# A change to a kernel

A Trainium2 kernel in raw Bass. Each change is traced through the code before it is run; then its result is given, and at the end why.

## The inputs

The reference program's inputs, by name, type and shape:

~~~text
x: float32 [2, 512, 128]
cond_1024: float32 [2, 128]
L0_cond_wi: float32 [128, 128]
L0_cond_ni: float32 [128]
L0_cond_wf: float32 [128, 128]
L0_cond_nf: float32 [128]
L0_cond_wg: float32 [128, 128]
L0_cond_ng: float32 [128]
L0_cond_wo: float32 [128, 128]
L0_cond_no_: float32 [128]
L0_cond_gn: float32 [128]
L0_cond_wm1: float32 [1024, 128]
L0_cond_nm1: float32 [128]
L0_cond_wm2: float32 [128, 512]
L0_cond_nm2: float32 [512]
L0_cond_wa0: float32 [128, 128]
L0_cond_na0: float32 [128]
L0_cond_wa1: float32 [1152, 128]
L0_cond_na1: float32 [128]
L0_cond_wa2: float32 [128, 576]
L0_cond_na2: float32 [576]
L0_cond_wa3: float32 [768, 128]
L0_cond_ba3: float32 [768]
L0_cond_na3: float32 [128]
L0_cond_wr: float32 [768]
L0_cond_wa4: float32 [768, 768]
L0_cond_ba4: float32 [768]
L0_cond_na4: float32 [768]
L1_cond_Wqkv: float32 [128, 384]
L1_cond_Wproj: float32 [128, 128]
L1_cond_bproj: float32 [128]
L1_cond_W1: float32 [128, 512]
L1_cond_b1: float32 [512]
L1_cond_W2: float32 [512, 128]
L1_cond_b2: float32 [128]
L1_cond_g1: float32 [128]
L1_cond_be1: float32 [128]
L1_cond_g2: float32 [128]
L1_cond_be2: float32 [128]
L1_cond_Wada: float32 [128, 768]
L1_cond_bada: float32 [768]
~~~

## The kernel

This version passes the check below. Parts that the changes do not touch are left out, as marked.

~~~python
from contextlib import ExitStack
import numpy as np
import concourse.bass as bass
import concourse.mybir as mybir
FP32 = mybir.dt.float32
BF16 = mybir.dt.bfloat16
ALU = mybir.AluOpType
ACT = mybir.ActivationFunctionType
AX = mybir.AxisListType
P = 128
B = 2
L = 512
D = 128
NT = L // P
H = 16
HD = D // H
MLP = 4 * D
ADA = 576
ADAC = -(-ADA // P)
OUT6 = 6 * D
OC = OUT6 // P
MAGIC = 12582912.0
CLIP = 1e-5
BIG = -1e30
def _spans(*items):
    at, out = 0, {}
    for name, width in items:
        out[name] = (at, at + width)
        at += width
    return out, at
CW, CW_N = _spans(("wa0", D), ("wa1", 2 * ADA), ("wa2", ADAC * D), ("wa3", OUT6))
MW, MW_N = _spans(("wi", D), ("wf", D), ("wg", D), ("wo", D), ("wm1", 2 * MLP), ("wm2", MLP))
LW, LW_N = _spans(("Wada", OUT6), ("Wqkv", 3 * D), ("Wproj", D), ("W1", MLP), ("W2", MLP))
CR, CR_N = _spans(("c", D), ("na0", D), ("na1", D), ("na2", ADAC * P), ("na3", D), ("ba3", OUT6),
                  ("wr", OUT6), ("na4", OUT6), ("sel", 2 * P))
BR, BR_N = _spans(("ni", D), ("nf", D), ("ng", D), ("gn", D), ("no", D), ("nm1", D), ("nm2", MLP),
                  ("ba4", OUT6))
CC, CC_N = _spans(("cT", B), ("g", 2), ("be", 2), ("b1", 4), ("bada", 4))
R1, R1_N = _spans(("bproj", D), ("b2", D), ("bgate", 2 * D))
KC, KC_N = _spans(("ident", P), ("maskQ", P), ("maskK", P))
MAIN = ["wi", "wf", "wg", "wo", "wm1", "wm2"]
WCOL = {n: i for i, n in enumerate(["wa0", "wa1", "wa2", "wa3", "wi", "wf", "wg", "wo", "wm1", "wm2", "wa4"])}
WCOUNT = {"wa0": D * D, "wa1": 2 * ADA * D, "wa2": D * ADA, "wa3": OUT6 * D, "wi": D * D, "wf": D * D,
          "wg": D * D, "wo": D * D, "wm1": 2 * MLP * D, "wm2": D * MLP, "wa4": OUT6 * OUT6}
Q_PART = [0, 0, 1, 1, 0, 2]
K_PART = [0, 1, 0, 1, 2, 0]
SROWS = HD * len(Q_PART)
XROWS = SROWS + 3
HG = 4
NG = H // HG
QK_SCALE = (HD ** -0.5, 1.0)
S_ITEMS = [(0, 0, 4), (1, 0, 2), (1, 2, 2)] + [(2, j, 1) for j in range(HG)] + [(3, j, 1) for j in range(HG)]
N_GROUPS = B * NG
def _rotation():
    order = []
    for n in range(N_GROUPS + 1):
        for i in range(len(S_ITEMS)):
            if n < N_GROUPS:
                order.append((n, i))
            if i == 2 and n >= 1:
                order.append((n - 1, "maxima"))
    return {what: k for k, what in enumerate(order)}
NUMBER = _rotation()
S_BANKS = (4, 5, 7)
E_OLD = {2: 3, 4: 4}
E_NEW = {6: 0, 8: 1, 10: 2}
PV_AT = {5: 0, 7: 1, 9: 2, 10: 3}
SEMAPHORES = ["atT_pe", "atT_ready", "at_pe", "attn_ready", "c_gate", "c_mean", "c_mm", "c_q", "c_root", "c_row",
    "c_scale", "c_ssq", "c_tr", "c_xq", "consts_set", "dq4_pe", "dve_seq", "fT_pe", "fT_ready", "f_ready",
    "g_ready", "gate_pe", "gelu_ready", "h_ready", "hrow_pe", "i_ready", "ld_bcast", "ld_col",
    "ld_const", "ld_l1", "ld_mainw", "ld_rows", "ld_x", "ln_root", "ln_var", "m_mean", "m_mm", "m_q",
    "m_root", "m_ssq", "m_tr", "m_xq", "masks_ready", "mod_pe", "mod_ready", "mx_ready", "niT_pe",
    "ni_ready", "nm_ready", "o_ready", "p_ready", "par_ready", "part0", "part1", "part2",
    "pr_pe", "prod_ready", "pv_pe", "pv_ready", "qk_pe", "rest_ready", "s_pe", "s_used",
    "sg_ready", "silu_c", "st_pe", "stack_init", "stored", "uhT_pe", "uh_ready", "v_pe", "v_ready",
    "w1_pe", "w2_pe", "wm1_pe", "wm2_pe", "wsum_ready", "wtot_pe", "x2_ready", "xh_ready", "xhatT_pe",
    "xhat_ready", "xmT_ready", "y_ready"]
def build(nc, x, cond_w, wa4, cond_rows, main_w, l1_w, bcast_rows, cols, rows1, consts, out):
    with ExitStack() as ctx:
        def allocator(stack):
            return lambda name, shape, dt=FP32: stack.enter_context(nc.sbuf_tensor(name, shape, dt))
        ps = ctx.enter_context(nc.psum_tensor("ps", [P, 8 * 512], FP32))
        def bank(i, n=1):
            return ps[:, i * 512:(i + n) * 512]
        sb = allocator(ctx)
        k_f = sb("k_f", [P, KC_N])
        k_b = sb("k_b", [P, KC_N], BF16)
# ... lines 88 to 98 left out
        scT = sb("scT", [P, B])
        modc = sb("modc", [P, 4, B])
        gcol = sb("gcol", [P, 2, B])
        scol = sb("scol", [P, 2, B])
        wproj_g = sb("wproj_g", [P, B, D])
        bproj_g = sb("bproj_g", [1, B, D])
        w2_g = sb("w2_g", [P, B, MLP])
        b2_g = sb("b2_g", [1, B, D])
        xmT = [sb(f"xmT{b}", [P, L]) for b in range(B)]
        part = [[[sb(f"part{b}{i}{p}", [P, L], BF16) for p in range(3)] for i in range(2)] for b in range(B)]
        rest = [[sb(f"rest{b}{i}", [P, L]) for i in range(2)] for b in range(B)]
        negmax = [sb(f"negmax{i}", [P, NT, HG]) for i in range(2)]
        nmrest = sb("nmrest", [P, NT, HG])
        nmpart = [sb(f"nmpart{i}", [P, NT, 3, HG], BF16) for i in range(2)]
        nmT = [sb(f"nmT{i}", [3 * HG, L], BF16) for i in range(2)]
        pvs = [sb(f"pvs{i}", [P, L]) for i in range(2)]
        rden = [sb(f"rden{i}", [P, NT * HG, 1]) for i in range(2)]
        attn = [sb(f"attn{b}", [P, NT, D]) for b in range(B)]
        main = ExitStack()
        mt = allocator(main)
        mwq = mt("mwq", [P, MW_N], BF16)
        brow = mt("brow", [P, BR_N])
# ... lines 121 to 127 left out
        minv = [mt(f"minv{b}", [P, 3, NT]) for b in range(B)]
        dq = [mt(f"dq{b}", [P, 3, NT]) for b in range(B)]
        junk = mt("junk", [P, 2 * ADA])
        wsum = mt("wsum", [P, 16])
        wmean = mt("wmean", [P, 16])
        winv = mt("winv", [P, 16])
        cond = ExitStack()
        ct = allocator(cond)
        cw = ct("cw", [P, CW_N])
# ... lines 137 to 148 left out
        dq4 = ct("dq4", [P, B])
        cond.close()
        mlp = ExitStack()
        lt = allocator(mlp)
        mx = [lt(f"mx{b}", [P, NT, D]) for b in range(B)]
        u3 = [lt(f"u3{b}", [P, 3, NT, D]) for b in range(B)]
        xq3 = [lt(f"xq3{b}", [P, 3, L], BF16) for b in range(B)]
        fg = [lt(f"fg{b}", [P, 3, NT, D]) for b in range(B)]
        fT = [lt(f"fT{b}", [P, L]) for b in range(B)]
        hT = [lt(f"hT{b}", [P, L]) for b in range(B)]
        orow = [lt(f"orow{b}", [P, NT, D]) for b in range(B)]
        sg = [[lt(f"sg{b}{i}", [P, MLP]) for i in range(2)] for b in range(B)]
        prod = [lt(f"prod{b}", [P, NT, MLP]) for b in range(B)]
        uh = [lt(f"uh{b}", [P, NT, MLP]) for b in range(B)]
        xh = [lt(f"xh{b}", [P, MLP // P, L], BF16) for b in range(B)]
        mlp.close()
        main.close()
        QS = [sb(f"QS{b}", [64, H, L], BF16) for b in range(B)]
        KS = [sb(f"KS{b}", [64, H, L], BF16) for b in range(B)]
        V1 = [sb(f"V1{b}", [P, NT, H, 32]) for b in range(B)]
        PT = [sb(f"PT{i}", [P, 5, 1024]) for i in range(2)]
        hid = [PT[b][:, 0:2, :].rearrange("p a n -> p (a n)") for b in range(B)]
        S = {n: ctx.enter_context(nc.semaphore(n)) for n in SEMAPHORES}
        ld_cw = [ctx.enter_context(nc.semaphore(f"ld_cw{i}")) for i in range(4)]
        q_stacked, k_stacked, nm_stacked = ([ctx.enter_context(nc.semaphore(f"{n}_stacked{i}")) for i in range(2)]
                                            for n in ("q", "k", "nm"))
        ld_w4 = [ctx.enter_context(nc.semaphore(f"ld_w4{i}")) for i in range(2)]
        ident = k_f[:, slice(*KC["ident"])]
        ident_b = k_b[:, slice(*KC["ident"])]
        maskq_b = k_b[:, slice(*KC["maskQ"])]
        maskk_b = k_b[:, slice(*KC["maskK"])]
        def tok(t, n=D):
            return slice(t * n, (t + 1) * n)
        def tiles(b):
            return slice(b * NT, (b + 1) * NT)
        def over_tiles(v):
            return v.unsqueeze(1).to_broadcast([P, NT, v.shape[-1]])
        def brow_of(name):
            return brow[:, slice(*BR[name])]
        def crow_of(name, n=None):
            a, z = CR[name]
            return crow[:, a:z if n is None else a + n]
        def par_of(b, i):
            return over_tiles(par[:, b, i * D:(i + 1) * D])
        def cs_of(k, i, j=1):
            return cs[:, k, i:i + j]
        def mean_of(name, p=P):
            return wmean[0:p, WCOL[name]:WCOL[name] + 1]
        def weights(name, c=None):
            a, z = (CW if name in CW else MW)[name]
            n = {"wa2": D, "wm2": D}.get(name, z - a)
            return (cwq if name in CW else mwq)[:, a + (c or 0) * n:a + (c or 0) * n + n]
        COND = [(D, 1, "na0", "wa0", D, 0), (D, 1, "na1", "wa1", 2 * ADA, 1), (ADA, ADAC, "na2", "wa2", D, 0),
                (D, 1, "na3", "wa3", OUT6, 1), (OUT6, OC, "na4", "wa4", OUT6, 0)]
        RMS = 5
        block = ctx.enter_context(nc.Block())
        @block.sync
        def _(sp):
            sp.dma_start(crow[:, :], cond_rows).then_inc(S["ld_rows"], 16)
            for i, name in enumerate(("wa0", "wa1", "wa2", "wa3")):
                sp.dma_start(cw[:, slice(*CW[name])], cond_w[:, slice(*CW[name])]).then_inc(ld_cw[i], 16)
                if i == 0:
                    sp.dma_start(k_f[:, :], consts).then_inc(S["ld_const"], 16)
                    sp.dma_start(ccol[:, :], cols).then_inc(S["ld_col"], 16)
            sp.dma_start(xs[:, :, :], x.rearrange("p (t d) -> p t d", d=D)).then_inc(S["ld_x"], 16)
            half = OC // 2
            for i in range(2):
                sp.dma_start(w4[:, half * i:half * (i + 1), :],
                             wa4[:, half * i * OUT6:half * (i + 1) * OUT6].rearrange("p (c n) -> p c n", n=OUT6)
                             ).then_inc(ld_w4[i], 16)
            sp.dma_start(mw[:, :], main_w).then_inc(S["ld_mainw"], 16)
            sp.dma_start(brow[:, :], bcast_rows.to_broadcast([P, BR_N])).then_inc(S["ld_bcast"], 16)
            sp.dma_start(row1[:, :], rows1).then_inc(S["ld_l1"], 16)
            sp.dma_start(lw[:, :], l1_w).then_inc(S["ld_l1"], 16)
            for b in range(B):
                sp.wait_ge(S["stack_init"], 2)
                for i, (stack, parts, done) in enumerate(((QS, Q_PART, q_stacked), (KS, K_PART, k_stacked))):
                    for want in range(3):
                        sp.wait_ge((S["part0"], S["part1"], S["part2"])[want], 2 * b + i + 1)
                        for slot in [s for s, p in enumerate(parts) if p == want]:
                            sp.dma_start(stack[b][slot * HD:(slot + 1) * HD, :, :],
                                         part[b][i][want][:, :]
                                         ).then_inc(done[b], 16)
            for n in range(B * NG):
                b, g = divmod(n, NG)
                sp.wait_ge(S["s_used"], NUMBER[n, "maxima"] + 1)
                sp.dma_start(QS[b][SROWS:XROWS, g * HG:(g + 1) * HG, :],
                             nmT[n % 2][:, :]
                             ).then_inc(nm_stacked[n % 2], 16)
            for b in range(B):
                sp.wait_ge(S["y_ready"], b + 1)
                sp.dma_start(out[:, b * NT * D:(b + 1) * NT * D].rearrange("p (t d) -> p t d", d=D),
                             xs[:, tiles(b), :]).then_inc(S["stored"], 16)
            sp.wait_ge(S["stored"], 16 * B)
        @block.gpsimd
        def _(pool):
            nc.gpsimd.memset(ones[:, :], 1.0).then_inc(S["consts_set"], 1)
            nc.gpsimd.memset(mhalf[:, :], -0.5).then_inc(S["consts_set"], 1)
            nc.gpsimd.memset(cu[:, :], 0.0).then_inc(S["consts_set"], 1)
            pool.wait_ge(S["consts_set"], 3)
            def root(r, v):
                return nc.gpsimd.tensor_tensor(r, v, mhalf[0:v.shape[0], 0:v.shape[-1]], ALU.pow)
            for n, k in enumerate((0, 1, 2, 3, RMS, 4)):
                pool.wait_ge(S["c_mean"], n + 1)
                root(cs_of(k, 2), cs_of(k, 1)).then_inc(S["c_root"], 1)
                if n == 1:
                    pool.wait_ge(S["ln_var"], 1)
                    root(rstd[:, :], veps[:, :]).then_inc(S["ln_root"], 1)
            for stage in range(3):
                for b in range(B):
                    pool.wait_ge(S["m_mean"], B * stage + b + 1)
                    root(rms[b][:, stage, :], vms[b][:, stage, :]).then_inc(S["m_root"], 1)
            for b in range(B):
                pool.wait_ge(S["ln_var"], 1 + b + 1)
                root(rstd[:, tiles(b)], veps[:, tiles(b)]).then_inc(S["ln_root"], 1)
            for stage in range(3, 5):
                for b in range(B):
                    pool.wait_ge(S["m_mean"], B * stage + b + 1)
                    root(rms[b][:, stage, :], vms[b][:, stage, :]).then_inc(S["m_root"], 1)
            for b in range(B):
                pool.wait_ge(S["ln_var"], 3 + b + 1)
                root(rstd[:, tiles(b)], veps[:, tiles(b)]).then_inc(S["ln_root"], 1)
            pool.wait_ge(S["x2_ready"], B)
            pool.wait_ge(S["ln_root"], 3 + B)
            for b in range(B):
                nc.gpsimd.memset(KS[b][32:64, :, :], 1.0).then_inc(S["stack_init"], 1)
            pool.wait_ge(S["stack_init"], B)
            for b in range(B):
                nc.gpsimd.memset(V1[b][:, :, :, HD + 1:32], 0.0).then_inc(S["stack_init"], 1)
                nc.gpsimd.memset(V1[b][:, :, :, HD:HD + 1], 1.0).then_inc(S["stack_init"], 1)
            for b in range(B):
                pool.wait_ge(S["ln_var"], 5 + b + 1)
                root(rstd[:, tiles(b)], veps[:, tiles(b)]).then_inc(S["ln_root"], 1)
        @block.scalar
        def _(act):
            def magnitudes(src, name, c=0):
                nc.scalar.activation(junk[:, 0:src.shape[-1]], src, ACT.Abs,
                                     accum_out=wsum[:, WCOL[name] + c:WCOL[name] + c + 1]
                                     ).then_inc(S["wsum_ready"], 1)
# ... lines 288 to 292 left out
            nc.scalar.activation(junk[0:B, 0:D], cy[:, 0:D], ACT.Square, accum_out=cs_of(0, 0)).then_inc(S["c_ssq"], 1)
            for i, name in enumerate(("wa0", "wa1", "wa2", "wa3")):
                act.wait_ge(ld_cw[i], 16)
                act.wait_ge(S["c_ssq"], 1)
# ... lines 297 to 339 left out
            ssqs = [0]
            def squares(src, b, stage, width=D, ts=range(NT)):
                ring = 4 if width == D else 2
                for t in ts:
                    old = ssqs[0] - (ring - 1 if width == D or ssqs[0] > 4 * B * NT else 0)
                    if old > 0:
                        act.wait_ge(S["m_ssq"], old)
                    at = ssqs[0] % ring * width
                    nc.scalar.activation(junk[:, at:at + width], src(t), ACT.Square,
                                         accum_out=ssq[b][:, stage, t:t + 1]).then_inc(S["m_ssq"], 1)
                    ssqs[0] += 1
            def to_columns(dst, src, n):
                act.wait_ge(S["m_tr"], n + 1)
                nc.scalar.activation(dst, src, ACT.Copy, bias=-MAGIC).then_inc(S["m_xq"], 1)
            for b in range(B):
                act.wait_ge(S["mx_ready"], b + 1)
                squares(lambda t: mx[b][:, t, :], b, 0)
            for b in range(B):
                for j in range(3):
                    to_columns(xq3[b][:, j, :], bank(4 * b + j), 3 * b + j)
            def gate(b, j, fn, done):
                act.wait_ge(S["m_mm"], 3 * b + j + 1)
                for t in range(NT):
                    ins = nc.scalar.activation(fg[b][:, j, t, :], bank(4 * b + (3, 0, 1)[j])[:, tok(t)], fn,
                                               scale=dq[b][:, j, t:t + 1])
                ins.then_inc(done, 1)
            for b in range(B):
                gate(b, 1, ACT.Sigmoid, S["f_ready"])
# ... lines 368 to 373 left out
            for b in range(B):
                act.wait_ge(S["hrow_pe"], b + 1)
                squares(lambda t: bank(4 * b)[:, tok(t)], b, 1)
            for b in range(B):
                act.wait_ge(S["o_ready"], b + 1)
                squares(lambda t: orow[b][:, t, :], b, 2)
            for b in range(B):
                to_columns(xq3[b][:, 0, :], bank(4 * b + 1), 6 + b)
            for b in range(B):
                act.wait_ge(S["mx_ready"], B + b + 1)
                squares(lambda t: mx[b][:, t, :], b, 3)
            for b in range(B):
                to_columns(xq3[b][:, 1, :], bank(4 * b + 3), 8 + b)
            for t in range(NT + 1):
                for b in range(B):
                    if t < NT:
                        act.wait_ge(S["wm1_pe"], B * t + b + 1)
                        if t >= 2:
                            act.wait_ge(S["prod_ready"], B * (t - 2) + b + 1)
                        nc.scalar.activation(sg[b][t % 2][:, :], bank(4 * b + 2 * (t % 2)), ACT.Silu,
                                             scale=dq[b][:, 0, t:t + 1]).then_inc(S["sg_ready"], 1)
                    if t >= 1:
                        act.wait_ge(S["prod_ready"], B * (t - 1) + b + 1)
                        squares(lambda t: prod[b][:, t, :], b, 4, MLP, [t - 1])
            for b in range(B):
                act.wait_ge(S["uhT_pe"], b + 1)
                for c in range(MLP // P):
                    nc.scalar.activation(xh[b][:, c, :], bank(4 * b + c), ACT.Copy, bias=-MAGIC
                                         ).then_inc(S["xh_ready"], 1)
            for b in range(B):
                act.wait_ge(S["xhatT_pe"], b + 1)
                act.wait_ge(S["mod_ready"], 1)
                nc.scalar.activation(xmT[b][:, :], bank(4 * b + 1), ACT.Identity, bias=scol[:, 0, b:b + 1],
                                     scale=gcol[:, 0, b:b + 1]).then_inc(S["xmT_ready"], 1)
            for b in range(B):
                for i in range(2):
                    act.wait_ge(S["qk_pe"], 2 * b + i + 1)
                    nc.scalar.activation(part[b][i][0][:, :], bank(4 * b + 2 + i), ACT.Copy,
                                         scale=QK_SCALE[i]).then_inc(S["part0"], 1)
                for i in range(2):
                    act.wait_ge(S["rest_ready"], 2 * b + i + 1)
                    nc.scalar.activation(part[b][i][1][:, :], rest[b][i][:, :], ACT.Copy).then_inc(S["part1"], 1)
                act.wait_ge(S["v_pe"], b + 1)
                act.wait_ge(S["stack_init"], 3 * B)
                nc.scalar.activation(V1[b][:, :, :, 0:HD].rearrange("p t h d -> p (t h) d"),
                                     bank(4 * b).rearrange("p (n d) -> p n d", d=HD), ACT.Copy
                                     ).then_inc(S["v_ready"], 1)
            def exp_slot(n, s):
                if s == 0 and n >= 2:
                    act.wait_ge(S["pv_pe"], n - 1)
                use = 5 * n + s
                act.wait_ge(S["st_pe"], use + 1)
                nc.scalar.activation(PT[n % 2][:, s, :], bank(2 * (use % 2), 2), ACT.Exp
                                     ).then_inc(S["p_ready"], 1)
            for n in range(N_GROUPS + 3):
                if n >= 3:
                    act.wait_ge(S["pv_pe"], n - 2)
                    if n >= 5:
                        act.wait_ge(S["at_pe"], n - 4)
                    nc.scalar.activation(pvs[(n - 3) % 2][:, :], bank(6), ACT.Copy).then_inc(S["pv_ready"], 1)
# ... lines 434 to 444 left out
            for b in range(B):
                for c in range(MLP // P):
                    act.wait_ge(S["w1_pe"], 4 * b + c + 1)
                    nc.scalar.activation(hid[b][:, c * L:(c + 1) * L], bank(4 * b + (c + 3) % 4), ACT.Gelu,
# ... lines 449 to 451 left out
        def _(dve):
            seq = [0]
            def then(ins):
                seq[0] += 1
                ins.then_inc(S["dve_seq"], 1)
                dve.wait_ge(S["dve_seq"], seq[0])
            V = nc.vector
            def means(first, n, total, count_of):
                dve.wait_ge(S["wtot_pe"], total)
                for j in range(n):
                    c = first + j
                    then(V.tensor_scalar(wmean[:, c:c + 1], bank(4 if first == 4 else 7)[:, c:c + 1], 1.0 / count_of[j], CLIP,
                                         ALU.mult, ALU.max))
                then(V.reciprocal(winv[:, first:first + n], wmean[:, first:first + n]))
            def ternary(dst, src, name):
                inv = winv[:, WCOL[name]:WCOL[name] + 1]
                n = src.shape[-1]
                then(V.tensor_scalar(dst, src, inv, 0.5, ALU.mult, ALU.is_gt))
                then(V.tensor_scalar(neg[:, 0:n], src, inv, -0.5, ALU.mult, ALU.is_lt))
                then(V.tensor_tensor(dst, dst, neg[:, 0:n], ALU.subtract))
            def ln_stats(ts, eps):
                for t in ts:
                    V.bn_stats(bnst[:, t, :], xs[:, t, :]).then_inc(S["dve_seq"], 1)
                    seq[0] += 1
                dve.wait_ge(S["dve_seq"], seq[0])
                for t in ts:
                    V.bn_aggr(bnmv[:, t, :], bnst[:, t, :]).then_inc(S["dve_seq"], 1)
                    seq[0] += 1
                dve.wait_ge(S["dve_seq"], seq[0])
                V.tensor_scalar(veps[:, ts[0]:ts[-1] + 1], bnmv[:, ts[0]:ts[-1] + 1, 1], eps, None, ALU.add
                                ).then_inc(S["ln_var"], 1)
            def ln_apply(ts, n, done=None):
                dve.wait_ge(S["ln_root"], n)
                for t in ts:
                    ins = V.tensor_scalar(xhat[:, t, :], xs[:, t, :], bnmv[:, t, 0:1], rstd[:, t:t + 1],
                                          ALU.subtract, ALU.mult)
                    if done is not None and t == ts[-1]:
                        ins.then_inc(done, 1)
                    elif t == ts[-1]:
                        then(ins)
            def c_mean(k, n, i, eps):
                dve.wait_ge(S["c_ssq"], i)
                V.tensor_scalar(cs_of(k, 1), cs_of(k, 0), 1.0 / n, eps, ALU.mult, ALU.add).then_inc(S["c_mean"], 1)
            def c_quantise(k, i):
                n, chunks, _, w, _, _ = COND[k]
                then(V.tensor_reduce(cs_of(k, 3), cu[:, 0:n], AX.X, ALU.max, apply_absolute_value=True))
                dve.wait_ge(S["c_root"], i)
                then(V.scalar_tensor_tensor(cs_of(k, 4), cs_of(k, 1), CLIP / 127, cs_of(k, 2), ALU.mult, ALU.mult))
                then(V.scalar_tensor_tensor(cs_of(k, 5), cs_of(k, 3), 1.0 / 127, cs_of(k, 4), ALU.mult, ALU.max))
                then(V.reciprocal(cs_of(k, 6), cs_of(k, 5)))
                V.tensor_scalar(cq[:, 0:chunks * P], cu[:, 0:chunks * P], cs_of(k, 6), MAGIC, ALU.mult, ALU.add
                                ).then_inc(S["c_q"], 1)
            def row_done(ins, i):
                ins.then_inc(S["c_row"], 1)
                dve.wait_ge(S["c_row"], i)
            def c_scale(k):
                n, chunks, _, w, _, _ = COND[k]
                V.scalar_tensor_tensor(cs_of(k, 7), cs_of(k, 5), mean_of(w, B), cs_of(k, 2), ALU.mult, ALU.mult
                                       ).then_inc(S["c_scale"], 1)
            def c_columns(k):
                chunks = COND[k][1]
                dve.wait_ge(S["c_tr"], k + 1)
                V.tensor_scalar(cxq[:, 0:chunks, :].rearrange("p c b -> p (c b)"), bank(6)[:, 0:chunks * B],
                                MAGIC, None, ALU.subtract).then_inc(S["c_xq"], 1)
# ... lines 516 to 619 left out
            def modulate(b, i):
                then(V.scalar_tensor_tensor(mx[b][:, :, :], par_of(b, i + 1), 1.0, xhat[:, tiles(b), :],
                                            ALU.add, ALU.mult))
                V.tensor_tensor(mx[b][:, :, :], mx[b][:, :, :], par_of(b, i), ALU.add).then_inc(S["mx_ready"], 1)
            def m_mean(b, stage, width=D, eps=1e-8):
                dve.wait_ge(S["m_ssq"], (B * stage + b + 1) * NT if width == D else B * NT * (stage + 1) - (B - 1 - b))
                V.tensor_scalar(vms[b][:, stage, :], ssq[b][:, stage, :], 1.0 / width, eps, ALU.mult, ALU.add
                                ).then_inc(S["m_mean"], 1)
            def m_steps(b, stage, names):
                n = len(names)
                dve.wait_ge(S["m_root"], B * stage + b + 1)
                then(V.scalar_tensor_tensor(guard[b][:, :], vms[b][:, stage, :], CLIP / 127, rms[b][:, stage, :],
                                            ALU.mult, ALU.mult))
                then(V.scalar_tensor_tensor(stepq[b][:, 0:n, :], amax[b][:, 0:n, :], 1.0 / 127,
                                            guard[b][:, :].unsqueeze(1).to_broadcast([P, n, NT]),
                                            ALU.mult, ALU.max))
                then(V.reciprocal(minv[b][:, 0:n, :], stepq[b][:, 0:n, :]))
                for j, name in enumerate(names):
                    V.scalar_tensor_tensor(dq[b][:, j, :], stepq[b][:, j, :], mean_of(name), rms[b][:, stage, :],
                                           ALU.mult, ALU.mult)
            def m_quantise(b, j):
                for t in range(NT):
                    ins = V.tensor_scalar(u3[b][:, j, t, :], u3[b][:, j, t, :], minv[b][:, j, t:t + 1], MAGIC,
                                          ALU.mult, ALU.add)
                ins.then_inc(S["m_q"], 1)
# ... lines 645 to 682 left out
            for b in range(B):
                m_steps(b, 2, ["wo"])
                m_quantise(b, 0)
            def residual(b, src, i, done=None):
                then_n = [V.scalar_tensor_tensor(mx[b][:, t, :], src[:, tok(t)], dq[b][:, 0, t:t + 1],
                                                 par[:, b, i * D:(i + 1) * D], ALU.mult, ALU.mult)
                          for t in range(NT)]
                then(then_n[-1])
                ins = V.tensor_tensor(xs[:, tiles(b), :], xs[:, tiles(b), :], mx[b][:, :, :], ALU.add)
                if done is not None:
                    seq_wait(ins, done, b + 1)
                else:
                    then(ins)
            def seq_wait(ins, done, value):
                ins.then_inc(done, 1)
                dve.wait_ge(done, value)
            for b in range(B):
                dve.wait_ge(S["m_mm"], 6 + b + 1)
# ... lines 701 to 705 left out
            for b in range(B):
                dve.wait_ge(S["mx_ready"], B + b + 1)
                then(V.tensor_tensor(u3[b][:, 0, :, :], mx[b][:, :, :], over_tiles(brow_of("nm1")), ALU.mult))
                m_mean(b, 3)
                then(V.tensor_reduce(amax[b][:, 0, :], u3[b][:, 0, :, :], AX.X, ALU.max, apply_absolute_value=True))
            for b in range(B):
                m_steps(b, 3, ["wm1"])
                m_quantise(b, 0)
            for t in range(NT):
                for b in range(B):
                    dve.wait_ge(S["sg_ready"], B * t + b + 1)
                    V.scalar_tensor_tensor(prod[b][:, t, :], bank(4 * b + 2 * (t % 2) + 1), dq[b][:, 0, t:t + 1],
                                           sg[b][t % 2][:, :], ALU.mult, ALU.mult).then_inc(S["prod_ready"], 1)
                    dve.wait_ge(S["prod_ready"], B * t + b + 1)
                    then(V.tensor_tensor(uh[b][:, t, :], prod[b][:, t, :], brow_of("nm2"), ALU.mult))
                    then(V.tensor_reduce(amax[b][:, 0, t:t + 1], uh[b][:, t, :], AX.X, ALU.max,
                                         apply_absolute_value=True))
            for b in range(B):
                m_mean(b, 4, MLP)
            for b in range(B):
                m_steps(b, 4, ["wm2"])
                for t in range(NT):
                    V.tensor_scalar(uh[b][:, t, :], uh[b][:, t, :], minv[b][:, 0, t:t + 1], MAGIC,
                                    ALU.mult, ALU.add).then_inc(S["uh_ready"], 1)
            for b in range(B):
                dve.wait_ge(S["wm2_pe"], b + 1)
                residual(b, bank(4 * b), 5, S["x2_ready"])
                ln_stats(list(range(b * NT, b * NT + NT)), 1e-5)
            for b in range(B):
                ln_apply(list(range(b * NT, b * NT + NT)), 3 + b + 1, S["xhat_ready"])
            for b in range(B):
                for i in range(2):
                    dve.wait_ge(S["part0"], 2 * b + i + 1)
                    V.scalar_tensor_tensor(rest[b][i][:, :], bank(4 * b + 2 + i), QK_SCALE[i], part[b][i][0][:, :],
                                           ALU.mult, ALU.subtract).then_inc(S["rest_ready"], 1)
                for i in range(2):
                    dve.wait_ge(S["part1"], 2 * b + i + 1)
                    V.tensor_tensor(part[b][i][2][:, :], rest[b][i][:, :], part[b][i][1][:, :], ALU.subtract
                                    ).then_inc(S["part2"], 1)
            def row_maxima(n, i):
                qt, h0, nh = S_ITEMS[i]
                k = NUMBER[n, i]
                w = (qt + 1) * P
                dve.wait_ge(S["s_pe"], k + 1)
                V.tensor_reduce(negmax[n % 2][:, qt, h0:h0 + nh],
                                bank(S_BANKS[k % 3])[:, 0:nh * w].rearrange("p (h w) -> p h w", w=w),
                                AX.X, ALU.max, negate=True).then_inc(S["s_used"], 1)
            def split_maxima(n):
                nm, pt = negmax[n % 2], nmpart[n % 2]
                dve.wait_ge(S["s_used"], NUMBER[n, len(S_ITEMS) - 1] + 1)
                then(V.tensor_copy(pt[:, :, 0, :], nm[:, :, :]))
                then(V.tensor_tensor(nmrest[:, :, :], nm[:, :, :], pt[:, :, 0, :], ALU.subtract))
                then(V.tensor_copy(pt[:, :, 1, :], nmrest[:, :, :]))
                V.tensor_tensor(pt[:, :, 2, :], nmrest[:, :, :], pt[:, :, 1, :], ALU.subtract
                                ).then_inc(S["nm_ready"], 1)
            def copy_maxima(n):
                k = NUMBER[n, "maxima"]
                dve.wait_ge(S["s_pe"], k + 1)
                if n >= 2:
                    dve.wait_ge(nm_stacked[n % 2], 16 * (n // 2))
                V.tensor_copy(nmT[n % 2][:, :], bank(S_BANKS[k % 3])[0:3 * HG, 0:L // 2].bitcast(BF16)
                              ).then_inc(S["s_used"], 1)
            def divide(n):
                b, g = divmod(n, NG)
                dve.wait_ge(S["at_pe"], n + 1)
                src = bank(6).rearrange("p (n w) -> p n w", w=32)
                then(V.reciprocal(rden[n % 2][:, :, :], src[:, :, HD:HD + 1]))
                V.tensor_tensor(attn[b][:, :, g * HG * HD:(g + 1) * HG * HD].rearrange("p t (h d) -> p t h d", d=HD),
                                src[:, :, 0:HD].rearrange("p (t h) d -> p t h d", h=HG),
                                rden[n % 2][:, :, :].rearrange("p (t h) d -> p t h d", h=HG)
                                .to_broadcast([P, NT, HG, HD]), ALU.mult).then_inc(S["attn_ready"], 1)
            for n in range(N_GROUPS + 3):
                for i in range(len(S_ITEMS)):
# ... lines 779 to 799 left out
        def _(pe):
            T = nc.tensor
            def totals(first, n, sums):
                pe.wait_ge(S["wsum_ready"], sums)
                bk = 4 if first == 4 else 7
                T.matmul(bank(bk)[:, first:first + n], ones[:, :], wsum[:, first:first + n], start=True, stop=True
                         ).then_inc(S["wtot_pe"], 1)
            def c_transpose(k):
                pe.wait_ge(S["c_q"], k + 1)
                for c in range(COND[k][1]):
                    ins = T.transpose(bank(6)[:, c * B:(c + 1) * B], cq[:, tok(c)], ident[0:B, 0:B])
                ins.then_inc(S["c_tr"], 1)
            def c_product(k):
                n, chunks, _, w, n_out, bk = COND[k]
                pe.wait_ge(S["c_xq"], k + 1)
                for a in range(0, n_out, 512):
                    z = min(a + 512, n_out)
                    for c in range(chunks):
                        ins = T.matmul(bank(bk + a // 512)[0:B, 0:z - a], cxq[:, c, :], weights(w, c)[:, a:z],
                                       start=(c == 0), stop=(c == chunks - 1))
                ins.then_inc(S["c_mm"], 1)
# ... lines 821 to 865 left out
            ins.then_inc(S["gate_pe"], 1)
            def to_columns(dst, src, done):
                for t in range(NT):
                    ins = T.transpose(dst[:, tok(t)], src(t), ident)
                ins.then_inc(done, 1)
            def rows_product(b, dst, j, name, done):
                for t in range(NT):
                    ins = T.matmul(dst[:, tok(t)], xq3[b][:, j, tok(t)], weights(name), start=True, stop=True)
                ins.then_inc(done, 1)
            pe.wait_ge(S["mod_ready"], 1)
            for b in range(B):
# ... lines 877 to 918 left out
            for b in range(B):
                pe.wait_ge(S["xh_ready"], 4 * (b + 1))
                for t in range(NT):
                    for c in range(MLP // P):
                        ins = T.matmul(bank(4 * b)[:, tok(t)], xh[b][:, c, tok(t)], weights("wm2", c),
                                       start=(c == 0), stop=(c == MLP // P - 1))
                ins.then_inc(S["wm2_pe"], 1)
            for b in range(B):
                pe.wait_ge(S["xhat_ready"], b + 1)
                to_columns(bank(4 * b + 1), lambda t: xhat[:, b * NT + t, :], S["xhatT_pe"])
            a = LW["Wqkv"][0]
            for b in range(B):
                pe.wait_ge(S["xmT_ready"], b + 1)
                for i in range(2):
                    T.matmul(bank(4 * b + 2 + i), lw[:, a + i * D:a + (i + 1) * D], xmT[b][:, :],
                             start=True, stop=True).then_inc(S["qk_pe"], 1)
                for t in range(NT):
                    ins = T.matmul(bank(4 * b)[:, tok(t)], xmT[b][:, tok(t)], lw[:, a + 2 * D:a + 3 * D],
                                   start=True, stop=True)
                ins.then_inc(S["v_pe"], 1)
            def score_item(n, i):
                b, g = divmod(n, NG)
                k = NUMBER[n, i]
                qt, h0, nh = S_ITEMS[i]
                w = (qt + 1) * P
                if k >= 3:
                    pe.wait_ge(S["s_used"], k - 2)
                if i == 0:
                    pe.wait_ge(q_stacked[b], 16 * len(Q_PART))
                    pe.wait_ge(k_stacked[b], 16 * len(K_PART))
                    pe.wait_ge(S["part2"], 2 * B)
                    pe.wait_ge(S["v_ready"], B)
                for j in range(nh):
                    h = g * HG + h0 + j
                    dst = bank(S_BANKS[k % 3])[:, j * w:(j + 1) * w]
                    T.matmul(dst, QS[b][0:SROWS, h, tok(qt)], KS[b][0:SROWS, h, 0:w], start=True, stop=False)
                    ins = T.matmul(dst[:, w - P:w], ident_b, maskq_b, start=False, stop=True)
                ins.then_inc(S["s_pe"], 1)
            def maxima(n):
                k = NUMBER[n, "maxima"]
                pe.wait_ge(S["s_used"], k - 2)
                pe.wait_ge(S["nm_ready"], n + 1)
                dst = bank(S_BANKS[k % 3])[0:3 * HG, 0:L // 2].bitcast(BF16)
                for t in range(NT):
                    ins = T.transpose(dst[:, tok(t)], nmpart[n % 2][:, t, :, :].rearrange("p a h -> p (a h)"), ident_b)
                ins.then_inc(S["s_pe"], 1)
            def exp_slot(n, s):
                b, g = divmod(n, NG)
                use = 5 * n + s
                if s == 0:
                    pe.wait_ge(nm_stacked[n % 2], 16 * (n // 2 + 1))
                if use >= 2:
                    pe.wait_ge(S["p_ready"], use - 1)
                ks = [(s, 0, 0), (s, 1, L), (s, 3, L + 3 * P)] if s < 4 else [(j, 2, 2 * P * j) for j in range(HG)]
                for j, kt, at in ks:
                    h = g * HG + j
                    dst = bank(2 * (use % 2), 2)[:, at:at + L - kt * P]
                    T.matmul(dst, KS[b][0:XROWS, h, tok(kt)], QS[b][0:XROWS, h, kt * P:L], start=True, stop=False)
                    ins = T.matmul(dst[:, 0:P], ident_b, maskk_b, start=False, stop=True)
                ins.then_inc(S["st_pe"], 1)
            def values(n, kt):
                b, g = divmod(n, NG)
                if kt == 0:
                    pe.wait_ge(S["p_ready"], 5 * (n + 1))
                    if n:
                        pe.wait_ge(S["attn_ready"], n)
                for j in range(HG):
                    at = (0, L, 4096 + 2 * P * j, L + 3 * P)[kt] + (0 if kt == 2 else 1024 * j)
                    src = PT[n % 2][:, :, :].rearrange("p s n -> p (s n)")[:, at:at + L - kt * P]
                    ins = T.matmul(bank(6)[32 * j:32 * (j + 1), kt * P:L], V1[b][:, kt, g * HG + j, :], src,
                                   start=(kt == 0), stop=(kt == NT - 1))
                if kt == NT - 1:
                    ins.then_inc(S["pv_pe"], 1)
            def values_rows(n):
                pe.wait_ge(S["pv_ready"], n + 1)
                to_columns(bank(6), lambda t: pvs[n % 2][:, tok(t)], S["at_pe"])
            for n in range(N_GROUPS + 3):
                for i in range(len(S_ITEMS)):
                    if n < N_GROUPS:
                        score_item(n, i)
                    if i == 2 and 1 <= n <= N_GROUPS:
                        maxima(n - 1)
                    if i in E_OLD and 2 <= n <= N_GROUPS + 1:
                        exp_slot(n - 2, E_OLD[i])
                    if i in E_NEW and 1 <= n <= N_GROUPS:
                        exp_slot(n - 1, E_NEW[i])
                    if i == 3 and n >= 3:
                        values_rows(n - 3)
                    if i in PV_AT and 2 <= n <= N_GROUPS + 1:
                        values(n - 2, PV_AT[i])
            for b in range(B):
                pe.wait_ge(S["attn_ready"], B * NG)
                to_columns(bank(4 * b), lambda t: attn[b][:, t, :], S["atT_pe"])
            for b in range(B):
                pe.wait_ge(S["atT_ready"], b + 1)
# ... lines 1014 to 1021 left out
            for b in range(B):
                pe.wait_ge(S["xmT_ready"], B + b + 1)
                for c in range(MLP // P):
                    T.matmul(bank(4 * b + (c + 3) % 4), lw[:, a + c * P:a + (c + 1) * P], xmT[b][:, :],
                             start=True, stop=True).then_inc(S["w1_pe"], 1)
            for b in range(B):
                pe.wait_ge(S["gelu_ready"], 4 * (b + 1))
# ... lines 1029 to 1035 left out
def kernel(**inputs):
# ... lines 1037 to 1042 left out
    def chunks(w):
        return w.reshape(-1, P, w.shape[1]).transpose(1, 0, 2).reshape(P, -1)
    def pad(v, n):
        return _np.concatenate([v, _np.zeros((n - v.shape[0],) + v.shape[1:], v.dtype)])
    def rows2(v):
        return _np.broadcast_to(v, (B, v.shape[-1]))
# ... lines 1049 to 1071 left out
    for name, v in packed.items():
        v = _np.ascontiguousarray(v)
        arrays[f"in_{name}"] = v
        args.append(nc.dram_tensor(f"in_{name}", v.shape, _mybir.dt.from_np(v.dtype), kind="ExternalInput").ap())
    args.append(nc.dram_tensor("out_rows", (P, B * NT * D), FP32, kind="ExternalOutput").ap())
# ... lines 1077 to 1081 left out
~~~

## The check

Each version is built for the chip and then run in the instruction-level simulator with its race detector on. The run must end, and the outputs must be finite and agree with the reference within bounds. A version can fail by a data race, a semaphore race, a deadlock, NaN or inf, wrong values, a read of memory that it has not written, or a refusal by the build. The simulator fills memory that was never written with NaN and refuses most reads of bytes that still belong to an earlier tile.

## Change 1, to the kernel above

~~~diff
--- before.py
+++ after.py
@@ -21,6 +21,7 @@
 OC = OUT6 // P
 MAGIC = 12582912.0
 CLIP = 1e-5
+BF16_ONES = 1.0 + 2.0 ** -9 - 2.0 ** -16
 BIG = -1e30
 def _spans(*items):
     at, out = 0, {}
@@ -46,6 +47,7 @@
 K_PART = [0, 1, 0, 1, 2, 0]
 SROWS = HD * len(Q_PART)
 XROWS = SROWS + 3
+ROWS = P // B
 HG = 4
 NG = H // HG
 QK_SCALE = (HD ** -0.5, 1.0)
@@ -105,8 +107,7 @@
         w2_g = sb("w2_g", [P, B, MLP])
         b2_g = sb("b2_g", [1, B, D])
         xmT = [sb(f"xmT{b}", [P, L]) for b in range(B)]
-        part = [[[sb(f"part{b}{i}{p}", [P, L], BF16) for p in range(3)] for i in range(2)] for b in range(B)]
-        rest = [[sb(f"rest{b}{i}", [P, L]) for i in range(2)] for b in range(B)]
+        QS = [sb(f"QS{b}", [P, H, L], BF16) for b in range(B)]
         negmax = [sb(f"negmax{i}", [P, NT, HG]) for i in range(2)]
         nmrest = sb("nmrest", [P, NT, HG])
         nmpart = [sb(f"nmpart{i}", [P, NT, 3, HG], BF16) for i in range(2)]
@@ -158,15 +159,20 @@
         hT = [lt(f"hT{b}", [P, L]) for b in range(B)]
         orow = [lt(f"orow{b}", [P, NT, D]) for b in range(B)]
         sg = [[lt(f"sg{b}{i}", [P, MLP]) for i in range(2)] for b in range(B)]
-        prod = [lt(f"prod{b}", [P, NT, MLP]) for b in range(B)]
+        prod = [[lt(f"prod{b}{i}", [P, MLP]) for i in range(2)] for b in range(B)]
         uh = [lt(f"uh{b}", [P, NT, MLP]) for b in range(B)]
         xh = [lt(f"xh{b}", [P, MLP // P, L], BF16) for b in range(B)]
         mlp.close()
         main.close()
-        QS = [sb(f"QS{b}", [64, H, L], BF16) for b in range(B)]
-        KS = [sb(f"KS{b}", [64, H, L], BF16) for b in range(B)]
-        V1 = [sb(f"V1{b}", [P, NT, H, 32]) for b in range(B)]
-        PT = [sb(f"PT{i}", [P, 5, 1024]) for i in range(2)]
+        KS = sb("KS", [P, H, L], BF16)
+        V1 = [sb(f"V1{b}", [P, NT, H, HD + 1]) for b in range(B)]
+        PT = [sb("PT0", [P, 5, 1024])]
+        splitting = ExitStack()
+        st = allocator(splitting)
+        part = [[[st(f"part{b}{i}{p}", [P, L], BF16) for p in range(3)] for i in range(2)] for b in range(B)]
+        rest = [[st(f"rest{b}{i}", [P, L]) for i in range(2)] for b in range(B)]
+        splitting.close()
+        PT.append(sb("PT1", [P, 5, 1024]))
         hid = [PT[b][:, 0:2, :].rearrange("p a n -> p (a n)") for b in range(B)]
         S = {n: ctx.enter_context(nc.semaphore(n)) for n in SEMAPHORES}
         ld_cw = [ctx.enter_context(nc.semaphore(f"ld_cw{i}")) for i in range(4)]
@@ -221,18 +227,18 @@
             sp.dma_start(row1[:, :], rows1).then_inc(S["ld_l1"], 16)
             sp.dma_start(lw[:, :], l1_w).then_inc(S["ld_l1"], 16)
             for b in range(B):
-                sp.wait_ge(S["stack_init"], 2)
-                for i, (stack, parts, done) in enumerate(((QS, Q_PART, q_stacked), (KS, K_PART, k_stacked))):
+                sp.wait_ge(S["stack_init"], B + 1)
+                for i, (stack, parts, done) in enumerate(((QS, Q_PART, q_stacked), ((KS, KS), K_PART, k_stacked))):
                     for want in range(3):
                         sp.wait_ge((S["part0"], S["part1"], S["part2"])[want], 2 * b + i + 1)
                         for slot in [s for s, p in enumerate(parts) if p == want]:
-                            sp.dma_start(stack[b][slot * HD:(slot + 1) * HD, :, :],
-                                         part[b][i][want][:, :]
+                            first = b * ROWS + slot * HD
+                            sp.dma_start(stack[b][first:first + HD, :, :], part[b][i][want][:, :]
                                          ).then_inc(done[b], 16)
             for n in range(B * NG):
                 b, g = divmod(n, NG)
                 sp.wait_ge(S["s_used"], NUMBER[n, "maxima"] + 1)
-                sp.dma_start(QS[b][SROWS:XROWS, g * HG:(g + 1) * HG, :],
+                sp.dma_start(QS[b][b * ROWS + SROWS:b * ROWS + XROWS, g * HG:(g + 1) * HG, :],
                              nmT[n % 2][:, :]
                              ).then_inc(nm_stacked[n % 2], 16)
             for b in range(B):
@@ -258,6 +264,8 @@
                 for b in range(B):
                     pool.wait_ge(S["m_mean"], B * stage + b + 1)
                     root(rms[b][:, stage, :], vms[b][:, stage, :]).then_inc(S["m_root"], 1)
+                if stage < B:
+                    nc.gpsimd.memset(QS[stage][:, :, :].bitcast(FP32), 0.0).then_inc(S["stack_init"], 1)
             for b in range(B):
                 pool.wait_ge(S["ln_var"], 1 + b + 1)
                 root(rstd[:, tiles(b)], veps[:, tiles(b)]).then_inc(S["ln_root"], 1)
@@ -270,11 +278,8 @@
                 root(rstd[:, tiles(b)], veps[:, tiles(b)]).then_inc(S["ln_root"], 1)
             pool.wait_ge(S["x2_ready"], B)
             pool.wait_ge(S["ln_root"], 3 + B)
-            for b in range(B):
-                nc.gpsimd.memset(KS[b][32:64, :, :], 1.0).then_inc(S["stack_init"], 1)
-            pool.wait_ge(S["stack_init"], B)
-            for b in range(B):
-                nc.gpsimd.memset(V1[b][:, :, :, HD + 1:32], 0.0).then_inc(S["stack_init"], 1)
+            nc.gpsimd.memset(KS[:, :, :].bitcast(FP32), BF16_ONES).then_inc(S["stack_init"], 1)
+            for b in range(B):
                 nc.gpsimd.memset(V1[b][:, :, :, HD:HD + 1], 1.0).then_inc(S["stack_init"], 1)
             for b in range(B):
                 pool.wait_ge(S["ln_var"], 5 + b + 1)
@@ -394,7 +399,7 @@
                                              scale=dq[b][:, 0, t:t + 1]).then_inc(S["sg_ready"], 1)
                     if t >= 1:
                         act.wait_ge(S["prod_ready"], B * (t - 1) + b + 1)
-                        squares(lambda t: prod[b][:, t, :], b, 4, MLP, [t - 1])
+                        squares(lambda t: prod[b][t % 2][:, :], b, 4, MLP, [t - 1])
             for b in range(B):
                 act.wait_ge(S["uhT_pe"], b + 1)
                 for c in range(MLP // P):
@@ -405,6 +410,7 @@
                 act.wait_ge(S["mod_ready"], 1)
                 nc.scalar.activation(xmT[b][:, :], bank(4 * b + 1), ACT.Identity, bias=scol[:, 0, b:b + 1],
                                      scale=gcol[:, 0, b:b + 1]).then_inc(S["xmT_ready"], 1)
+            act.wait_ge(S["x2_ready"], B)
             for b in range(B):
                 for i in range(2):
                     act.wait_ge(S["qk_pe"], 2 * b + i + 1)
@@ -414,13 +420,16 @@
                     act.wait_ge(S["rest_ready"], 2 * b + i + 1)
                     nc.scalar.activation(part[b][i][1][:, :], rest[b][i][:, :], ACT.Copy).then_inc(S["part1"], 1)
                 act.wait_ge(S["v_pe"], b + 1)
-                act.wait_ge(S["stack_init"], 3 * B)
                 nc.scalar.activation(V1[b][:, :, :, 0:HD].rearrange("p t h d -> p (t h) d"),
                                      bank(4 * b).rearrange("p (n d) -> p n d", d=HD), ACT.Copy
                                      ).then_inc(S["v_ready"], 1)
             def exp_slot(n, s):
                 if s == 0 and n >= 2:
                     act.wait_ge(S["pv_pe"], n - 1)
+                if s == 0 and n == 1:
+                    for b in range(B):
+                        act.wait_ge(q_stacked[b], 16 * len(Q_PART))
+                        act.wait_ge(k_stacked[b], 16 * len(K_PART))
                 use = 5 * n + s
                 act.wait_ge(S["st_pe"], use + 1)
                 nc.scalar.activation(PT[n % 2][:, s, :], bank(2 * (use % 2), 2), ACT.Exp
@@ -714,10 +723,12 @@
             for t in range(NT):
                 for b in range(B):
                     dve.wait_ge(S["sg_ready"], B * t + b + 1)
-                    V.scalar_tensor_tensor(prod[b][:, t, :], bank(4 * b + 2 * (t % 2) + 1), dq[b][:, 0, t:t + 1],
+                    if t >= 2:
+                        dve.wait_ge(S["m_ssq"], 4 * B * NT + B * (t - 2) + b + 1)
+                    V.scalar_tensor_tensor(prod[b][t % 2][:, :], bank(4 * b + 2 * (t % 2) + 1), dq[b][:, 0, t:t + 1],
                                            sg[b][t % 2][:, :], ALU.mult, ALU.mult).then_inc(S["prod_ready"], 1)
                     dve.wait_ge(S["prod_ready"], B * t + b + 1)
-                    then(V.tensor_tensor(uh[b][:, t, :], prod[b][:, t, :], brow_of("nm2"), ALU.mult))
+                    then(V.tensor_tensor(uh[b][:, t, :], prod[b][t % 2][:, :], brow_of("nm2"), ALU.mult))
                     then(V.tensor_reduce(amax[b][:, 0, t:t + 1], uh[b][:, t, :], AX.X, ALU.max,
                                          apply_absolute_value=True))
             for b in range(B):
@@ -945,13 +956,15 @@
                     pe.wait_ge(S["s_used"], k - 2)
                 if i == 0:
                     pe.wait_ge(q_stacked[b], 16 * len(Q_PART))
-                    pe.wait_ge(k_stacked[b], 16 * len(K_PART))
+                    for c in range(B):
+                        pe.wait_ge(k_stacked[c], 16 * len(K_PART))
                     pe.wait_ge(S["part2"], 2 * B)
                     pe.wait_ge(S["v_ready"], B)
+                    pe.wait_ge(S["stack_init"], 2 * B + 1)
                 for j in range(nh):
                     h = g * HG + h0 + j
                     dst = bank(S_BANKS[k % 3])[:, j * w:(j + 1) * w]
-                    T.matmul(dst, QS[b][0:SROWS, h, tok(qt)], KS[b][0:SROWS, h, 0:w], start=True, stop=False)
+                    T.matmul(dst, QS[b][:, h, tok(qt)], KS[:, h, 0:w], start=True, stop=False)
                     ins = T.matmul(dst[:, w - P:w], ident_b, maskq_b, start=False, stop=True)
                 ins.then_inc(S["s_pe"], 1)
             def maxima(n):
@@ -973,7 +986,7 @@
                 for j, kt, at in ks:
                     h = g * HG + j
                     dst = bank(2 * (use % 2), 2)[:, at:at + L - kt * P]
-                    T.matmul(dst, KS[b][0:XROWS, h, tok(kt)], QS[b][0:XROWS, h, kt * P:L], start=True, stop=False)
+                    T.matmul(dst, KS[:, h, tok(kt)], QS[b][:, h, kt * P:L], start=True, stop=False)
                     ins = T.matmul(dst[:, 0:P], ident_b, maskk_b, start=False, stop=True)
                 ins.then_inc(S["st_pe"], 1)
             def values(n, kt):
@@ -985,7 +998,7 @@
                 for j in range(HG):
                     at = (0, L, 4096 + 2 * P * j, L + 3 * P)[kt] + (0 if kt == 2 else 1024 * j)
                     src = PT[n % 2][:, :, :].rearrange("p s n -> p (s n)")[:, at:at + L - kt * P]
-                    ins = T.matmul(bank(6)[32 * j:32 * (j + 1), kt * P:L], V1[b][:, kt, g * HG + j, :], src,
+                    ins = T.matmul(bank(6)[32 * j:32 * j + HD + 1, kt * P:L], V1[b][:, kt, g * HG + j, :], src,
                                    start=(kt == 0), stop=(kt == NT - 1))
                 if kt == NT - 1:
                     ins.then_inc(S["pv_pe"], 1)
~~~

### Trace

1. Hunks in order.
- `BF16_ONES` and `ROWS = 64` are added.
- `QS` moves ahead of the main region as [128, 16, 512] BF16, one per b. `part` and `rest` leave that place.
- `prod` becomes two [P, MLP] slots per b.
- `KS` becomes one shared tensor and `V1` is 9 wide. `part`/`rest` sit in a closed stack and `PT1` takes their bytes.
- SP: wait `stack_init` 3, stack rows start at `b * ROWS`, and the maxima rows shift likewise.
- Pool: two QS memsets, one KS memset, two V1 column memsets. Its own wait on `stack_init` is removed.
- ACT: new `prod` index, an `x2_ready` wait, the `stack_init` wait removed, stacked waits at n == 1.
- DVE: an `m_ssq` wait for t >= 2.
- PE: waits for both k_stacked and `stack_init` 5, K = 128 products, and `values` writing 9 rows per quadrant.

2. The constant. FP32 1.0 is 0x3F800000. 2^-9 is 2^14 ulps (0x4000) and 2^-16 is 2^7 ulps (0x80), so the sum is 0x3F803F80: two BF16 ones. `KS[:, :, :].bitcast(FP32)` therefore fills every BF16 with 1.0. The QS bitcast with 0.0 gives zeros. L is even, so both casts divide evenly.

3. Space. QS adds 32768 B per partition before main, and 12 × 1024 + 4 × 2048 = 20480 leaves: +12288. `prod` falls from 16384 to 8192, so the MLP phase peak rises by 4096. After main the region falls from 122880 to 16384 + 4608 + 20480 + 20480 = 61952. Several tiles of the persistent and main regions are in left-out lines, so the total cannot be formed; the growth is small. Printed sizes plus plausible hidden ones stay below about 208 KiB.

4. Do the shared-K products give the right score? HD = 8, SROWS = 48, XROWS = 51. For b = 1 the stack rows are 64 to 111 and the maxima rows 112 to 114. In QS[1], rows 0 to 63 and 115 to 127 are zero from the memset. KS holds finite values everywhere: batch 0 in rows 0 to 47, ones in 48 to 63, batch 1 in 64 to 111, ones above. The foreign half contributes 0 × finite = 0. Rows 112 to 114 contribute nm × 1. The half-width formula is preserved for `exp_slot`.

5. `score_item` used to stop at SROWS and now includes the maxima rows. Do they hold maxima already? The DMA for group n writes only heads `g * HG:(g + 1) * HG`, after `s_used` reaches NUMBER[n, "maxima"] + 1. For n = 0 the order is (0,0)..(0,10), (1,0), (1,1), (1,2), (0,maxima), numbers 0 to 14. `copy_maxima` waits `s_pe` 15, so all eleven score items of group 0 have read zeros there. Items of group 1 running beside that DMA read heads 4 to 7, disjoint from heads 0 to 3. At n = 4 the other QS is used. The last group is the same. No race and no wrong maximum.

6. Are the stacks initialised before the DMAs? `stack_init` gets 1 and 2 from QS, 3 from KS, 4 and 5 from V1, all on Pool. Could 3 be met by a V1 increment, now that the Pool wait is gone? Each Q7 core finishes its share of KS before its share of V1, and completion needs all eight cores, so KS completes first. The same intermediate-count pattern appears in `m_root`, where root b = 1 does not await root b = 0. `sp.wait_ge(S["stack_init"], B + 1)` thus covers QS and KS. PE waits 5, the full sum: 2 + 1 + 2.

7. KS overlays the start of main (`mwq`, `brow` and others). The memset waits `x2_ready` 2 and `ln_root` 5. By then `wm2_pe` was awaited by DVE, PE had awaited `xh_ready`, and DVE had awaited every `m_ssq`. Earlier readers on PE, ACT and DVE are done. `ln_root` 5 also follows `ln_var` 5, after the bn statistics. QS overlays nothing, so its early memsets need no guard; they only delay later roots.

8. `V1` is written by ACT in columns 0:8 while Pool may write column 8. The old wait of 3 * B is removed. The bytes are disjoint: element stride 9, ACT takes 8 and Pool the ninth. Old main bytes beneath are covered for ACT by `act.wait_ge(S["x2_ready"], B)`. A detector working by spans rather than by elements would object; nothing printed suggests so. The merge `(t h)` holds since t's step is 16 × 9. PE awaits both writers.

9. `part`/`rest` against PT1: sizes match, 20480 B. Readers of `part` are ACT, DVE and SP DMAs. ACT's exp of n = 1, s = 0 waits q_stacked and k_stacked at 96 for both b: six DMAs of 16 each, the full counts. The part2 DMAs waited `part2`, whose producer was the last reader of `rest`. ACT's own read of `rest` gave `part1`, which DVE awaited. All accesses end before the write. PT0 and V1 lie outside this region. The first `part` write follows `x2_ready` and `qk_pe`. No cycle: stacking does not need any exp.

10. `prod` slots. t = 2, b = 0 reuses slot 0: wait 4 × 2 × 4 + 0 + 1 = 33. The squares of stages 0 to 3 are 8 each, 32 in all; (0,0) of stage 4 is the 33rd. t = 3, b = 1 waits 36: (1,1), the 36th. ACT issues squares (t-2, b) in its iteration t-1, before `sg` (t, b), so DVE's wait cannot close a loop. DVE's own `uh` read of the slot ended in `then`. The ACT lambda takes its parameter t - 1, which selects the right slot.

11. Bank 6 now has rows 32j+9..32j+31 unwritten by `values`, yet ACT copies `bank(6)` whole into `pvs`. Are those bytes written? `T.matmul(bank(4 * b + 2 + i)` with b = 1, i = 0 filled all 128 rows and 512 columns earlier. Later groups find the full transposes of `values_rows`. `start=True` clears bits, not data, as the Trainium skill's PSUM page states, so the rows stay finite. After the transpose they land in columns 9 to 31 of each 32; `divide` reads only 0:HD and HD. Stale values are moved, not summed, so they do not grow. Each j has its own quadrant, so starts do not clear one another. Output starts 0/32/64/96 with 9 columns are legal.

12. PE's wait for both k_stacked comes before any score. SP's four groups of DMAs need ACT and DVE work only; ACT's V1 copy needs `v_pe`. No cycle. Bank 4's V copy is still awaited through `v_ready` before scores use bank 4.

13. No fault was found. The riskiest new accesses are ACT's exp into PT1 over `part`, closed by `act.wait_ge(k_stacked[b], 16 * len(K_PART))` with its q twin, and the stale rows of bank 6, closed by the earlier full write and by `src[:, :, 0:HD]`. Remaining doubt lies in the unformed space total and the interleaved V1 writes. The forecast is a pass.

Verdict before the run: it passes the check (chance of passing: 83 in 100).

### Result

The version passed the check.

## Why change 1 passed

A near version failed with a data race:

~~~text
RaceCondition: Single-core race (core 0)
READ(V10) without proper synchronization with prior op WRITE(V10) which is Pool instruction #33, but this READ is only synchronized with Pool instructions through #32.
Prior Instruction I-178 :  PL Memset out=[dt.float32@V10_set+8:[[576, 128], [9, 64]]] mode=Const constant=1065353216  update:S[stack_init]++1
Current Instruction I-2128 :  PE Matmult wait:S[p_ready]>=5 out=[dt.float32@ps_set+3072:[[4096, 9], [1, 512]]] in=[dt.float32@PT0_set:[[5120, 128], [1, 512]], dt.float32@V10_set:[[576, 128], [1, 9]]] start_tensor_calc=True stop_tensor_calc=False tile_size=(128, 32) tile_position=(0, 0) 
~~~

From that version to this one:

~~~diff
--- before.py
+++ after.py
@@ -961,4 +961,5 @@
                     pe.wait_ge(S["part2"], 2 * B)
                     pe.wait_ge(S["v_ready"], B)
+                    pe.wait_ge(S["stack_init"], 2 * B + 1)
                 for j in range(nh):
                     h = g * HG + h0 + j
~~~

The place shown to break is the ones column of `V1`. Pool writes it with `nc.gpsimd.memset(V1[b][:, :, :, HD:HD + 1], 1.0)`, and PE reads it in `values`. The kernel before the change had `act.wait_ge(S["stack_init"], 3 * B)` ahead of ACT's V1 copy. PE reached the memsets through that wait and then `v_ready`. The change deletes the ACT wait, so `v_ready` no longer says anything about Pool's `V1` memsets.

The line that restores the order is `pe.wait_ge(S["stack_init"], 2 * B + 1)` in `score_item`. Its 5 is every increment: two for QS, one for KS, two for V1. All scores, and so every `values`, come later on PE.

The near version differs by that line alone. Its message names the pair: the Pool memset I-178, output pattern `[[576, 128], [9, 64]]` at `V10_set+8`, against the PE matmul I-2128 reading `V10_set`. PE was ordered with Pool only through #32, and the memset is #33. SP's wait for 3 proves the QS and KS memsets, not the V1 ones.

The deciding rule, from the message, is that a cross-engine read must be ordered after the write by a chain of waits. The Trainium skill's architecture page agrees that engines synchronise only through semaphores.

On a chip. No chip run of this version is shown, and a pass in the simulator leaves that open.

The trace in hindsight. The forecast was right. Step 6 decided it with "PE waits 5, the full sum: 2 + 1 + 2", and step 8 applied it: "PE awaits both writers". Recounts agree: maxima of group 0 is number 14, the `m_ssq` waits are 33 and 36, each stack takes 96, and the region after main goes from 122880 to 61952 bytes. Two side statements are false, and neither changes the forecast. Step 9 lists ACT among the readers of `part`, but ACT only writes `part` and reads `rest`. Step 12 says that SP's stacking DMAs need ACT and DVE work only, but they also wait for Pool through `sp.wait_ge(S["stack_init"], B + 1)`, and ACT's first parts wait for PE through `qk_pe`. There is still no cycle, because neither Pool's memsets nor those PE products wait for the stacking. The last step ranks PT1 and bank 6 as riskiest and leaves out the PE wait, the one line whose absence is shown to fail. Step 3 rested on left-out allocations and a guess at the total. The pass settles that the space fits and that the checker accepts the interleaved V1 writes.

To carry over. When a change deletes a semaphore wait on one engine, list the later readers and writers on other engines that were ordered through it, and check that each is still ordered after the write, by its own wait or by a chain of waits, with a count that shows that write complete.
